# A change to a kernel

A Trainium2 kernel in raw Bass. Each change is traced through the code before it is run; then its result is given, and at the end why.

## The inputs

From the reference program:

~~~python
kernel_name = 'mk_lm_tower_d2_tok_ids512_r4_0f3d0c'
~~~

The reference program's inputs, by name, type and shape:

~~~text
x: int32 [4, 512]
L0_tok_emb_table: float32 [16, 89]
L0_tok_proj_w: float32 [528, 39]
L0_tok_proj_b: float32 [39]
L0_attn_W_q: float32 [8, 128, 64]
L0_attn_W_k: float32 [8, 128, 64]
L0_attn_W_v: float32 [8, 128, 64]
L0_attn_W_o: float32 [8, 64, 128]
L0_ffn_router_w: float32 [128, 4]
L0_ffn_router_b: float32 [4]
L0_ffn_enc_w1: float32 [4, 128, 256]
L0_ffn_enc_b1: float32 [4, 256]
L0_ffn_enc_w2: float32 [4, 256, 256]
L0_ffn_enc_b2: float32 [4, 256]
L0_ffn_enc_g: float32 [4, 256]
L0_ffn_enc_beta: float32 [4, 256]
L0_ffn_attn_in_w: float32 [4, 256, 768]
L0_ffn_attn_in_b: float32 [4, 768]
L0_ffn_attn_out_w: float32 [4, 256, 256]
L0_ffn_attn_out_b: float32 [4, 256]
L0_ffn_lstm_wi_f: float32 [4, 256, 1024]
L0_ffn_lstm_wh_f: float32 [4, 256, 1024]
L0_ffn_lstm_b_f: float32 [4, 1024]
L0_ffn_lstm_wi_b: float32 [4, 256, 1024]
L0_ffn_lstm_wh_b: float32 [4, 256, 1024]
L0_ffn_lstm_b_b: float32 [4, 1024]
L0_ffn_sig_w1: float32 [4, 512, 256]
L0_ffn_sig_b1: float32 [4, 256]
L0_ffn_sig_w2: float32 [4, 256, 256]
L0_ffn_sig_b2: float32 [4, 256]
L0_ffn_tan_w1: float32 [4, 512, 256]
L0_ffn_tan_b1: float32 [4, 256]
L0_ffn_tan_w2: float32 [4, 256, 256]
L0_ffn_tan_b2: float32 [4, 256]
L0_ffn_dec_w1: float32 [4, 256, 256]
L0_ffn_dec_b1: float32 [4, 256]
L0_ffn_dec_w2: float32 [4, 256, 128]
L0_ffn_dec_b2: float32 [4, 128]
L0_ffn_dec_g: float32 [4, 128]
L0_ffn_dec_beta: float32 [4, 128]
L1_attn_A_log: float32 [64]
L1_attn_B_mat: float32 [64, 128]
L1_attn_C_mat: float32 [128, 64]
L1_attn_D_vec: float32 [128]
L1_attn_dt_w: float32 [1, 128]
L1_attn_dt_b: float32 [1]
L1_attn_gamma: float32 [128]
L1_attn_beta: float32 [128]
L1_ffn_W1: float32 [128, 128]
L1_ffn_b1: float32 [128]
L1_ffn_W2: float32 [128, 128]
L1_ffn_b2: float32 [128]
~~~

## The kernel

This version passes the check below. Parts that the changes do not touch are left out, as marked.

~~~python
import concourse.bass as bass
from concourse import mybir
from contextlib import ExitStack
import numpy as np
F32 = mybir.dt.float32
BF16 = mybir.dt.bfloat16
I32 = mybir.dt.int32
ALU = mybir.AluOpType
ACT = mybir.ActivationFunctionType
AX = mybir.AxisListType
P = 128
B, S, D = 4, 512, 128
TOK = B * S
TILES = TOK // P
BT = S // P
# ... lines 16 to 22 left out
AH, ADK = 8, 64
E, DM, NH, DH = 4, 256, 16, 16
KH = DM // P
G4 = 4 * DM
NST = 64
def columns(*widths):
    at, out = 0, {}
# ... lines 30 to 34 left out
ATT, ATT_W = columns(("aow", KH * DM), ("wi", 2 * KH * G4))
# ... lines 36 to 38 left out
BLOCKS = G4 // P
# ... lines 40 to 45 left out
        def _(dve):
            for s in signals[0::4]:
                dve.sem_clear(s)
        @block.scalar
        def _(act):
            for s in signals[1::4]:
                act.sem_clear(s)
        @block.tensor
        def _(pe):
            for s in signals[2::4]:
                pe.sem_clear(s)
        @block.sync
        def _(sp):
            for s in signals[3::4]:
                sp.sem_clear(s)
class Core:
    def __init__(self, nc, ctx):
        self.nc, self.ctx = nc, ctx
# ... lines 64 to 69 left out
    def sb(self, ctx, name, shape, dt=F32):
        return ctx.enter_context(self.nc.sbuf_tensor(name, shape, dt))
    def sems(self, tag, names):
        made = [self.stage.enter_context(self.nc.semaphore(f"{tag}_{n}")) for n in names.split()]
        self.made += made
        return made
    def run(self, stage, d):
        self.made = []
# ... lines 78 to 80 left out
def embed(core, d):
    nc = core.nc
    half = BF // 2 * VOCAB
    with ExitStack() as ctx:
# ... lines 85 to 102 left out
        loaded, zeroed, placed, cast, hot, dft_done, squared, summed, mag_ready, enc_done, enc_ready, h_done, h_kept = \
# ... lines 104 to 106 left out
            def _(sp):
                for dst, src in ((ids_fr, d["ids_frames"]), (vocab_row, d["vocab_row"]), (dft, d["dft"]),
                                 (vocab_col, d["vocab_col"]), (proj, d["proj_w"]), (up, d["upsample"]),
                                 (core.ident, d["ident"])):
                    sp.dma_start(dst[:], src).then_inc(loaded, 16)
                sp.dma_start(ids_tok[:], d["ids"].partition_broadcast(VOCAB)).then_inc(loaded, 16)
                sp.wait_ge(zeroed, 3)
                sp.dma_start(table[:, 0:D_EMB], d["emb_table"]).then_inc(placed, 16)
                sp.dma_start(bias[:, D_EMB:D], d["proj_b"].unsqueeze(0)).then_inc(placed, 16)
# ... lines 116 to 164 left out
            def _(act):
                for part in range(2):
                    for n in range(2):
                        act.wait_ge(dft_done, 2 * part + n + 1)
                        nc.scalar.activation(sq[:, part, n * half:(n + 1) * half],
                                             core.bank[2 * part + n][0:N_FREQ, 0:half],
                                             ACT.Square).then_inc(squared, 1)
                act.wait_ge(summed, 1)
                nc.scalar.activation(mag[:].rearrange("p f v -> p (f v)"), power[:], ACT.Sqrt).then_inc(mag_ready, 1)
# ... lines 174 to 200 left out
            def _(act):
                act.wait_ge(var_done, 1)
                nc.scalar.activation(std[:], var[:], ACT.Sqrt).then_inc(std_done, 1)
                for g in range(4):
                    act.wait_ge(turned, g + 1)
                    nc.scalar.activation(core.xT[:, g * 512:(g + 1) * 512], core.bank[g][:], ACT.Copy).then_inc(kept, 1)
            @block.tensor
            def _(pe):
                for t in range(TILES):
                    pe.wait_ge(normed, t + 1)
                    last = nc.tensor.transpose(core.bank[t // 4][:, (t % 4) * P:(t % 4 + 1) * P], core.xn[:, t],
                                               core.ident[:])
                    if t % 4 == 3:
                        last.then_inc(turned, 1)
def causal_attention(core, d):
# ... lines 216 to 222 left out
    with ExitStack() as ctx:
# ... lines 224 to 230 left out
        pT = core.sb(ctx, "apT", [P, 2, 5, S])
# ... lines 232 to 253 left out
        with nc.Block() as block:
            @block.sync
            def _(sp):
                sp.dma_start(w[:], d["attn_w"]).then_inc(loaded, 16)
                for half in range(2):
                    for part in range(2):
                        rows = slice(half * ADK, (half + 1) * ADK)
                        sp.dma_start(fold[rows, part, 0], d["ident"][part * ADK:(part + 1) * ADK]).then_inc(loaded, 16)
                        sp.dma_start(fold[rows, part, 1], d["causal"][part * ADK:(part + 1) * ADK]).then_inc(loaded, 16)
                sp.wait_ge(loaded, 9 * 16)
            @block.tensor
            def _(pe):
# ... lines 266 to 277 left out
                def score(u):
# ... lines 279 to 282 left out
                    lo, hi = qt * P, (qt + 1) * P
                    for head in range(2):
                        rows = slice(head * ADK, (head + 1) * ADK)
                        nc.tensor.matmul(bank[SCORE_BANKS[u % 2][head]][:, 0:hi], qT[rows, n, b * S + lo:b * S + hi],
                                         kT[rows, n, b * S:b * S + hi], start=True, stop=False)
                    for part in range(2):
                        for head in range(2):
                            rows = slice(head * ADK, (head + 1) * ADK)
# ... lines 291 to 293 left out
                def turn(pair, piece):
# ... lines 295 to 305 left out
                    for head in range(2):
                        for kt in range(BT):
# ... lines 308 to 310 left out
                            for qt in range(kt, BT):
                                lo = at + (qt - kt) * P
# ... lines 313 to 315 left out
                def values(pair):
# ... lines 317 to 319 left out
                    for kt in (0, 1, 3, 2):
# ... lines 321 to 327 left out
                        for head in range(2):
                            piece, at = turned_at(head, kt)
# ... lines 330 to 463 left out
def router(core, d):
    nc = core.nc
    with ExitStack() as ctx:
# ... lines 467 to 475 left out
        with nc.Block() as block:
            @block.sync
            def _(sp):
                sp.dma_start(rw[:], d["router_w"]).then_inc(loaded, 16)
                sp.dma_start(rb[:], d["router_b"].partition_broadcast(P)).then_inc(loaded, 16)
            @block.tensor
            def _(pe):
                pe.wait_ge(loaded, 32)
                for t in range(TILES):
                    last = nc.tensor.matmul(core.bank[0][:, t * E:(t + 1) * E], core.xT[:, t * P:(t + 1) * P], rw[:],
                                            start=True, stop=True)
                last.then_inc(logits_mm, 1)
            @block.vector
            def _(dve):
# ... lines 490 to 493 left out
                nc.vector.tensor_tensor(logit[:], core.bank[0][:, 0:TILES * E].rearrange("p (t e) -> p t e", e=E),
                                        rb[:].unsqueeze(1).broadcast_to([P, TILES, E]), ALU.add).then_inc(step, 1)
# ... lines 496 to 498 left out
                nc.vector.tensor_tensor(shifted[:], logit[:], wide(top[:]), ALU.subtract).then_inc(shifted_ready, 1)
# ... lines 500 to 504 left out
                nc.vector.tensor_tensor(core.route[:], ex[:], wide(inv[:]), ALU.mult)
            @block.scalar
# ... lines 507 to 512 stand in the diff
        steps = E * B
        w = core.sb(ctx, "ew", [P, 2, ENC_W])
        cols = core.sb(ctx, "ecols", [P, 2, COLS_W])
        rows = core.sb(ctx, "erows", [P, 2, 2, 2, DM])
# ... lines 517 to 523 left out
        parts = core.sb(ctx, "eparts", [P, 2, 2, 3, KH, S], BF16)
        vx = core.sb(ctx, "evx", [P, 2, BT, NH, DH + 1])
        stats = core.sb(ctx, "estats", [P, BT, 6])
        mv = core.sb(ctx, "emv", [P, BT, 2])
# ... lines 528 to 533 stand in the diff
                  "vmm vkept")
        ew1_in, ew2_in, qkv_in, vectors_in = (core.sems("ee", f"{n}0 {n}1") for n in ("ew1", "ew2", "qkv", "vec"))
        part1, part2, part3, rested = (core.sems("ee", f"{n}q {n}k") for n in ("p1", "p2", "p3", "rest"))
        qk_out = [core.sems("ee", "qout0 qout1"), core.sems("ee", "kout0 kout1")]
        vx_out = core.sems("ee", "vout0 vout1")
        def weight(s, name, part, lo, n):
            width = {"ew1": DM, "ew2": DM, "qkv": 3 * DM}[name]
            at = ENC[name] + part * width + lo
            return w[:, s // B % 2, at:at + n]
        def col(s, name, part):
# ... lines 544 to 546 left out
            def _(dve):
                nc.vector.memset(vx[:], 1.0)
        with nc.Block() as block:
            @block.sync
            def _(sp):
                def load_expert(e):
                    half = e % 2
                    for lo, hi, signal in ((0, ENC["ew2"], ew1_in), (ENC["ew2"], ENC["qkv"], ew2_in),
                                           (ENC["qkv"], ENC_W, qkv_in)):
                        sp.dma_start(w[:, half, lo:hi], d["w_encode"][e, :, lo:hi]).then_inc(signal[half], 16)
                        if lo == 0:
                            sp.dma_start(cols[:, half], d["cols"][e]).then_inc(vectors_in[half], 16)
                            for n, name in enumerate(("eb2", "vb")):
                                for twice in range(2):
                                    sp.dma_start(rows[:, half, n, twice], d["rows"][e, ROWS[name]:ROWS[name] + DM]
                                                 .partition_broadcast(P)).then_inc(vectors_in[half], 16)
                def store_part(b, side, part):
                    sp.wait_ge((part1, part2, part3)[part][side], b + 1)
                    sp.dma_start(d["qk"][b, side, part].rearrange("(c p) n -> p c n", p=P),
                                 parts[:, b % 2, side, part]).then_inc(qk_out[side][b % 2], 16)
                def store_later_parts(b):
# ... lines 568 to 575 stand in the diff
                    if b > 0:
                        store_later_parts(b - 1)
                    sp.wait_ge(v_kept, 2 * b + 2)
                    sp.dma_start(d["vx"][b], vx[:, b % 2].rearrange("p t h r -> p (t h r)")
# ... lines 580 to 590 stand in the diff
                    if b > 0:
                        pe.wait_ge(h1_kept, 2 * b)
# ... lines 593 to 718 left out
            def _(act):
# ... lines 720 to 729 left out
                def first_part(b, side):
# ... lines 731 to 733 left out
                    nc.scalar.activation(parts[:, b % 2, side, 0], qk[:, side], ACT.Copy).then_inc(part1[side], 1)
                def second_parts(b):
                    for side in (1, 0):
                        act.wait_ge(rested[side], b + 1)
                        nc.scalar.activation(parts[:, b % 2, side, 1], rest[:, side], ACT.Copy
                                             ).then_inc(part2[side], 1)
                relu(0)
                root(0)
                for b in range(steps):
# ... lines 743 to 755 left out
                    for c in range(KH):
                        act.wait_ge(qk_mm, 4 * b + KH + c + 1)
                        if b > 0:
                            act.wait_ge(rested[0], b)
# ... lines 760 to 762 left out
                second_parts(steps - 1)
PAIRS = ((0, 0), (0, 1), (0, 2), (1, 0), (1, 1), (2, 0))
# ... lines 765 to 793 stand in the diff
                  "oturned inverted on onturned oTkept amm akept zmm zkept")
        qk_in = core.sems("ba", "qkin0 qkin1")
        vx_in = core.sems("ba", "vxin0 vxin1")
# ... lines 797 to 803 stand in the diff
        PRODUCTS_IN_STEP = (1, 2, 1, 2, 1, 2, 1, 2, 1, 2, 1)
        LAST_STEP = HEADS + 6
# ... lines 806 to 816 left out
        def product_bank(slab, n):
            return bank[LATE_BANKS[n % len(LATE_BANKS)] if slab == SLABS - 1 else 7]
# ... lines 819 to 822 left out
        with nc.Block() as block:
            @block.sync
            def _(sp):
                def load_heads(slab, half):
                    heads = slice(half * NH // 2, (half + 1) * NH // 2)
                    for side, dst in ((0, qp), (1, kp)):
                        for n, pair in enumerate(PAIRS):
# ... lines 830 to 833 left out
                                 ).then_inc(vx_in[slab % 2], 16)
                def load_out_weights(e):
# ... lines 836 to 848 stand in the diff
                load_out_weights(0)
                load_columns(0)
                for way in range(2):
                    load_in_weights(0, way)
                for slab in range(SLABS + 1):
                    if 0 < slab < SLABS:
                        sp.wait_ge(scored_t, BT * NH * slab)
                        load_heads(slab, 1)
                    if slab >= 2:
                        store_products(slab - 2, 1)
                        if (slab - 2) % B == B - 1 and slab < SLABS:
# ... lines 860 to 862 left out
                    if slab < SLABS - 1:
                        if slab > 0:
                            sp.wait_ge(valued, NH * slab)
                        load_values(slab + 1)
                        sp.wait_ge(scored_t, BT * NH * slab + BT * NH // 2)
# ... lines 868 to 875 stand in the diff
                        store_products(slab - 1, 0)
# ... lines 877 to 886 stand in the diff
                    h = j % NH
                    if qt == 0 and h % (NH // 2) == 0:
# ... lines 889 to 891 left out
                    nc.tensor.matmul(bank[qt % 2][:], qp[0:KROWS, h, qt * P:(qt + 1) * P], kp[0:KROWS, h],
                                     start=True, stop=True).then_inc(scored, 1)
                def turn_maxima(j):
                    pe.wait_ge(part3, j + 1)
# ... lines 896 to 901 left out
                def score_t(j, kt):
# ... lines 903 to 907 left out
                    nc.tensor.matmul(bank[2 + n % 3][:], kp[:, h, kt * P:(kt + 1) * P], qp[:, h], start=True,
                                     stop=True).then_inc(scored_t, 1)
# ... lines 910 to 921 left out
                def turn_values(slab, qt):
# ... lines 923 to 931 left out
                    last.then_inc(o_turned, 1)
# ... lines 933 to 953 left out
                def product(slab, n, k):
                    way, block = divmod(n, BLOCKS)
                    if k == 0:
                        held = len(LATE_BANKS) if slab == SLABS - 1 else 1
                        if n == 0:
                            pe.wait_ge(a_kept, KH * (slab + 1))
                        elif n >= held:
# ... lines 961 to 968 stand in the diff
                pe.wait_ge(zeroed, 3)
                for j in range(LAST_STEP):
                    slab, at = turned_in(j)
                    made, first, end = products_of(j)
# ... lines 973 to 1020 left out
            def _(dve):
                def largest(j, qt):
                    dve.wait_ge(scored, BT * j + qt + 1)
                    if j >= NH and qt == 0:
                        dve.wait_ge(part3, j - NH + 1)
                    nc.vector.tensor_reduce(negmax[:, j % NH, qt:qt + 1], bank[qt % 2][:], AX.X, ALU.max,
                                            negate=True).then_inc(maxed, 1)
                def divide(slab, qt):
                    heads = turn_bank(slab, qt)[:].rearrange("p (h r) -> p h r", r=32)
                    dve.wait_ge(o_turned, BT * slab + qt + 1)
# ... lines 1031 to 1037 left out
                def keep_product(slab, n):
                    way, block = divmod(n, BLOCKS)
                    dve.wait_ge(z_mm, NH * slab + n + 1)
                    if n == 0 and slab % B == 0:
# ... lines 1042 to 1048 stand in the diff
                nc.vector.tensor_copy(ident16[:], core.ident[:]).then_inc(zeroed, 1)
                nc.vector.memset(bank[6][:], 0.0).then_inc(zeroed, 1)
                for j in range(LAST_STEP + 1):
                    slab, at = turned_in(j)
                    earlier, first_before, end_before = products_of(j - 1)
                    made, first, end = products_of(j)
# ... lines 1055 to 1077 left out
            def _(pool):
                def split(j):
                    negated = negmax[:, j % NH]
                    parts = [maxparts[:, j % 2, :, n] for n in range(3)]
# ... lines 1082 to 1096 left out
            def _(act):
# ... lines 1098 to 1144 left out
                keep_values(SLABS * 4 - 1)
                for k in range(KH):
                    keep_divided(SLABS - 1, k)
# ... lines 1148 to 1154 stand in the diff
UNITS = KH * 2 * B
PE_STEPS = 4
HS_STEPS = 32
TURN = 2 * HS_STEPS
def recurrence(core, d):
    nc, bank = core.nc, core.bank
# ... lines 1161 to 1172 stand in the diff
        gate = core.sb(ctx, "lgate", [P, chains, 3, UNITS])
        gc = core.sb(ctx, "lgc", [P, chains, 2, UNITS])
        prod = core.sb(ctx, "lprod", [P, chains, 2, UNITS])
        tc = core.sb(ctx, "ltc", [P, chains, UNITS])
        state = core.sb(ctx, "lstate", [P, chains, 2, KH, 4, ROWS_OF_8])
        width = chains * 2 * KH * 4 * ROWS_OF_8
        whole = state[:].bitcast(BF16)
        top = whole.rearrange("p x e k m (r two) -> p x e k m r two", two=2)[:, :, :, :, :, :, 1]
        def part_of_state(x, m):
            at = x * 2 * KH * 4 * ROWS_OF_8 + m * ROWS_OF_8
            return bass.AP(state[:].tensor, at, [[width, P], [4 * ROWS_OF_8, KH], [KH * 4 * ROWS_OF_8 + B, 2], [1, B]])
# ... lines 1184 to 1188 left out
        def four(name):
            return core.sems("ls", " ".join(f"{name}{x}" for x in range(chains)))
        (made, turned, paired, summed, gated, multiplied, celled, tanhed, stated, rest1, ready, placed) = (
            four(n) for n in ("made", "turned", "paired", "summed", "gated", "multiplied", "celled", "tanhed", "stated", "rest1",
# ... lines 1193 to 1256 stand in the diff
                with pe.Fori(0, S // PE_STEPS) as turn:
                    for i in range(PE_STEPS):
                        for x, (way, g) in enumerate(CHAINS):
                            pe.wait_ge(ready[x], PE_STEPS * turn + i + 1)
                            for k in range(KH):
                                for n in range(PARTS):
                                    for e in range(2):
                                        for q in range(QUARTERS):
# ... lines 1265 to 1269 left out
                            last.then_inc(made[x], 1)
            @block.vector
            def _(dve):
                def turn_products(x, t):
                    dve.wait_ge(made[x], t + 1)
                    nc.vector.transpose(tz[:, x].rearrange("p (n w) -> p n w", w=SLOT)[:, :, 0:32],
                                        bank[x][:, 0:256].rearrange("p (n c) -> p n c", n=BLOCKS)).then_inc(turned[x], 1)
                def sum_pairs(x, t):
                    dve.wait_ge(placed[x], t + 1)
                    dve.wait_ge(turned[x], t + 1)
                    rows = tz[:, x].rearrange("p (n m r) -> p m n r", n=BLOCKS, r=ROWS_OF_8)
                    nc.vector.tensor_tensor(half[:, x], rows[:, 1:3], rows[:, 3:5], ALU.add).then_inc(paired[x], 1)
# ... lines 1282 to 1300 left out
                def last_of_state(x, t):
                    dve.wait_ge(rest1[x], t + 2)
                    nc.vector.tensor_tensor(part_of_state(x, 3), part_of_state(x, 2), top_of_state(x, 2), ALU.subtract
                                            ).then_inc(ready[x], 1)
# ... lines 1305 to 1321 left out
            def _(act):
                def gates(x, t):
                    act.wait_ge(summed[x], t + 1)
                    nc.scalar.activation(gate[:, x], z[:, x, 0:3], ACT.Sigmoid)
                    nc.scalar.activation(gc[:, x, 0], z[:, x, 3], ACT.Tanh).then_inc(gated[x], 1)
                def tanh_cell(x, t):
                    act.wait_ge(celled[x], t + 2)
                    nc.scalar.activation(tc[:, x], gc[:, x, 1], ACT.Tanh).then_inc(tanhed[x], 1)
                for t in range(S):
                    for x in range(chains):
                        tanh_cell((x - 1) % chains, t + (x - 1) // chains)
                        gates(x, t)
# ... lines 1334 to 1339 stand in the diff
                    out = hs[:, way, i // HS_STEPS % 2, :, 8 * g:8 * g + 8, at]
                    return nc.gpsimd.tensor_tensor(out.rearrange("p k (e b) -> p k e b", e=2), units(gate[:, x, 2]),
                                                   units(tc[:, x]), ALU.mult)
                def place_input(x, i):
# ... lines 1344 to 1361 stand in the diff
            @block.sync
            def _(sp):
                def both(way, steps):
                    for x, (w, g) in enumerate(CHAINS):
                        if w == way:
                            sp.wait_ge(placed[x], steps)
                def store_and_load(turn, more):
                    for c in range(TURN // ZX_STEPS):
                        for way in range(2):
                            if more or c < 2:
                                both(way, TURN * turn + ZX_STEPS * (c + 1))
                                load_zx(sp, way, TURN // ZX_STEPS * turn + (c + 2), c % 2)
# ... lines 1374 to 1379 stand in the diff
                for way in range(2):
                    for buf in range(2):
                        sp.wait_ge(hs_out[way][buf], 16 * (S // TURN) + 1)
    core.lstm.close()
def experts_after(core, d):
    nc, bank = core.nc, core.bank
    STEPS = E * B
    Y_BANK = 2
    with ExitStack() as ctx:
        w = core.sb(ctx, "cw", [P, 2, POST_W])
        cols = core.sb(ctx, "ccols", [P, 2, COLS_W])
        rows = core.sb(ctx, "crows", [P, 2, 3 * D])
# ... lines 1392 to 1406 left out
        (hid_mm, hid_kept, gate_mm, gate_kept, product, d1_mm, d1_kept, y_mm,
         y_kept, weighted, stats_done, mv_done, var_done, std_done, rstd_done, normed, gained, shifted, summed
         ) = core.sems(
# ... lines 1410 to 1626 left out
            def _(sp):
                for dst, src in ((bT, d["B_T"]), (dtw, d["dt_w"]), (alog, d["A_log"]), (cT, d["C_T"]),
                                 (dtb, d["dt_b"].partition_broadcast(P)), (drow, d["D_vec"].partition_broadcast(P)),
                                 (gamma, d["gamma"].partition_broadcast(P)), (beta, d["beta"].partition_broadcast(P))):
                    sp.dma_start(dst[:], src).then_inc(loaded, 16)
# ... lines 1632 to 1651 left out
            def _(act):
                act.wait_ge(loaded, 8 * 16)
                nc.scalar.activation(a[:], alog[:], ACT.Exp).then_inc(a_exp, 1)
                for p in range(PAIRS):
                    act.wait_ge(dt_mm, 2 * p + 2)
                    nc.scalar.activation(sig[:, p], bank[p][:], ACT.Sigmoid, bias=dtb[:, 0:1]).then_inc(sig_done, 1)
                act.wait_ge(a_ready, 1)
                for p in range(PAIRS):
                    act.wait_ge(dt_done, p + 1)
                    nc.scalar.activation(da[:, p], dt[:, p], ACT.Exp, scale=nega[:, 0:1]).then_inc(da_done, 1)
                act.wait_ge(var_done, 1)
                nc.scalar.activation(std[:], var[:], ACT.Sqrt).then_inc(std_done, 1)
# ... lines 1664 to 1722 left out
            def _(sp):
                for dst, src in ((w, d["mix_w"]), (keep, d["tril_T"]), (b1, d["mix_b1"]),
                                 (b2, d["mix_b2"].partition_broadcast(P))):
                    sp.dma_start(dst[:], src).then_inc(loaded, 16)
            @block.vector
            def _(dve):
                dve.wait_ge(loaded, 64)
                nc.vector.tensor_tensor(wm[:], w[:], keep[:].unsqueeze(1).broadcast_to([P, 2, P]), ALU.mult
                                        ).then_inc(masked, 1)
                nc.vector.tensor_tensor(hb[:], core.h[:], b2[:].unsqueeze(1).broadcast_to([P, TILES, D]), ALU.add
                                        ).then_inc(biased, 1)
                dve.wait_ge(biased, 1)
                for b in range(B):
                    dve.wait_ge(mm2, b + 1)
                    nc.vector.tensor_tensor(core.h[:, b * BT:(b + 1) * BT],
                                            bank[4 + b][:].rearrange("p (t d) -> p t d", d=D),
                                            hb[:, b * BT:(b + 1) * BT], ALU.add)
            @block.tensor
            def _(pe):
                pe.wait_ge(masked, 1)
                for b in range(B):
                    nc.tensor.matmul(bank[b][:], wm[:, 0], core.xT[:, b * S:(b + 1) * S], start=True,
                                     stop=True).then_inc(mm1, 1)
                for b in range(B):
                    pe.wait_ge(acted, b + 1)
                    for t in range(BT):
                        last = nc.tensor.matmul(bank[4 + b][:, t * D:(t + 1) * D], act_out[:, b, t * P:(t + 1) * P],
                                                wm[:, 1], start=True, stop=True)
                    last.then_inc(mm2, 1)
            @block.scalar
            def _(act):
                act.wait_ge(loaded, 64)
                for b in range(B):
                    act.wait_ge(mm1, b + 1)
                    nc.scalar.activation(act_out[:, b], bank[b][:], ACT.Gelu, bias=b1[:, 0:1]).then_inc(acted, 1)
# ... lines 1758 to 1762 left out
        def _(sp):
            sp.dma_start(d["out"].rearrange("(t p) d -> p t d", p=P), core.h[:]).then_inc(stored, 16)
            sp.wait_ge(stored, 16)
def pack(x, **w):
# ... lines 1767 to 1774 left out
    def rows(a):
# ... lines 1776 to 1819 left out
    wh = n.stack([permute_gates(spread(ff["lstm_wh_" + c])) for c in "fb"])
    wh = wh.reshape(2, E // 2, 2, KH, P, BLOCKS, 4, 32)
# ... lines 1822 to 1834 left out
def build(nc, d):
    with ExitStack() as ctx:
        core = Core(nc, ctx)
# ... lines 1838 to 1843 stand in the diff
        core.run(store, d)
PHASES = [
# ... lines 1846 to 1871 left out
~~~

## The check

Each version is built for the chip and then run in the instruction-level simulator with its race detector on. The run must end, and the outputs must be finite and agree with the reference within bounds. A version can fail by a data race, a semaphore race, a deadlock, NaN or inf, wrong values, a read of memory that it has not written, or a refusal by the build. The simulator fills memory that was never written with NaN and refuses most reads of bytes that still belong to an earlier tile.

## Change 1, to the kernel above

~~~diff
--- before.py
+++ after.py
@@ -507,6 +507,8 @@
             def _(act):
                 act.wait_ge(shifted_ready, 1)
                 nc.scalar.activation(ex[:], shifted[:], ACT.Exp).then_inc(ex_ready, 1)
+PARTS = 3
+PIECES, PIECE = 2 * (E // 2) * KH, 2 * G4
 def experts_encode(core, d):
     nc, bank = core.nc, core.bank
     with ExitStack() as ctx:
@@ -528,6 +530,11 @@
         var = core.sb(ctx, "evar", [P, BT])
         std = core.sb(ctx, "estd", [P, BT])
         rstd = core.sb(ctx, "erstd", [P, BT])
+        wh = core.sb(ctx, "ewh", [P, 2, PIECE])
+        wh_rest = core.sb(ctx, "ewhrest", [P, PIECE])
+        wh_parts = core.sb(ctx, "ewhparts", [P, 2, PARTS, PIECE], BF16)
+        wh_part1, wh_rested, wh_part2, wh_part3 = core.sems("ee", "whp1 whrested whp2 whp3")
+        wh_in, wh_out = (core.sems("ee", f"{n}0 {n}1") for n in ("whin", "whout"))
         (qbs_done, h1_mm, h1_kept, h2_mm, h2_kept, stats_done, mv_done, var_done, std_done, rstd_done, normed,
          hn_turned, hT_kept, qk_mm, q_kept, k_kept, v_mm, v_kept) = core.sems(
             "ee", "qbs h1mm h1kept h2mm h2kept stats mv var std rstd normed hnturned hTkept qkmm qkept kkept "
@@ -568,8 +575,16 @@
                     for side in (1, 0):
                         for part in (1, 2):
                             store_part(b, side, part)
+                def load_piece(i):
+                    sp.dma_start(wh[:, i % 2], d["wh"][:, i * PIECE:(i + 1) * PIECE]).then_inc(wh_in[i % 2], 16)
+                def store_piece(i):
+                    sp.wait_ge(wh_part3, i + 1)
+                    sp.dma_start(d["wh_parts"][:, i * PARTS * PIECE:(i + 1) * PARTS * PIECE],
+                                 wh_parts[:, i % 2].rearrange("p n c -> p (n c)")).then_inc(wh_out[i % 2], 16)
                 load_expert(0)
                 load_expert(1)
+                for i in range(2):
+                    load_piece(i)
                 for b in range(steps):
                     for side in (1, 0):
                         store_part(b, side, 0)
@@ -580,11 +595,32 @@
                                  ).then_inc(vx_out[b % 2], 16)
                     if b % B == B - 1 and b // B + 2 < E:
                         load_expert(b // B + 2)
+                    if b % 2 == 1:
+                        store_piece(b // 2)
+                        if b // 2 + 2 < PIECES:
+                            load_piece(b // 2 + 2)
                 store_later_parts(steps - 1)
                 for parity in range(2):
+                    sp.wait_ge(wh_out[parity], PIECES // 2 * 16)
                     for side in range(2):
                         sp.wait_ge(qk_out[side][parity], steps // 2 * 48)
                     sp.wait_ge(vx_out[parity], steps // 2 * 16)
+            @block.gpsimd
+            def _(pool):
+                for i in range(PIECES):
+                    parts_of = [wh_parts[:, i % 2, n] for n in range(PARTS)]
+                    pool.wait_ge(wh_in[i % 2], 16 * (i // 2 + 1))
+                    if i >= 2:
+                        pool.wait_ge(wh_out[i % 2], 16 * (i // 2))
+                    nc.gpsimd.tensor_copy(parts_of[0], wh[:, i % 2]).then_inc(wh_part1, 1)
+                    pool.wait_ge(wh_part1, i + 1)
+                    if i > 0:
+                        pool.wait_ge(wh_part3, i)
+                    nc.gpsimd.tensor_tensor(wh_rest[:], wh[:, i % 2], parts_of[0], ALU.subtract).then_inc(wh_rested, 1)
+                    pool.wait_ge(wh_rested, i + 1)
+                    nc.gpsimd.tensor_copy(parts_of[1], wh_rest[:]).then_inc(wh_part2, 1)
+                    pool.wait_ge(wh_part2, i + 1)
+                    nc.gpsimd.tensor_tensor(parts_of[2], wh_rest[:], parts_of[1], ALU.subtract).then_inc(wh_part3, 1)
             @block.tensor
             def _(pe):
                 def encode1(b):
@@ -765,29 +801,36 @@
 KROWS = len(PAIRS) * DH
 RING = 8
 ZX_STEPS = 16
+SLABS = E * B
 def experts_attend(core, d):
     nc, bank = core.nc, core.bank
     core.lstm = core.ctx.enter_context(ExitStack())
-    core.wh = core.sb(core.lstm, "wh", [P, 2 * E * KH * G4])
-    (wh_in,) = core.sems("ba", "whin")
+    core.parts = core.sb(core.lstm, "lparts", [P, PIECES * PARTS * PIECE], BF16)
+    core.zx_first = core.sb(core.lstm, "lzxfirst", [P, 2, SLABS, BLOCKS, ZX_STEPS])
+    core.zx_second = core.sb(core.lstm, "lzxsecond", [P, 2, SLABS, BLOCKS, ZX_STEPS])
+    core.z_last = core.lstm.enter_context(nc.semaphore("ls_zlast"))
+    parts_in, zx_first_in = core.sems("ba", "partsin zxfirst")
+    RING_END = RING * BT * S * 2
     with ExitStack() as ctx:
-        w = core.sb(ctx, "bw", [P, ATT_W])
+        w = core.sb(ctx, "bw", [P, ATT_W - KH * G4])
+        wi = (core.zx_first[:, 0].rearrange("p g n t -> p (g n t)"), w[:, ATT["wi"]:])
         cols = core.sb(ctx, "bcols", [P, COLS_W])
-        qp = core.sb(ctx, "bqp", [KROWS + 3, NH, S], BF16)
-        kp = core.sb(ctx, "bkp", [KROWS + 3, NH, S], BF16)
+        qp, kp = (core.parts[0:KROWS + 3, RING_END + n * NH * S:RING_END + (n + 1) * NH * S].rearrange(
+            "p (h s) -> p h s", h=NH) for n in range(2))
         vx = core.sb(ctx, "bvx", [P, 2, BT, NH, DH + 1])
-        pT = core.wh[:].rearrange("p (r t s) -> p r t s", r=RING, t=BT)
+        pT = core.parts[:, 0:RING_END].bitcast(F32).rearrange("p (r t s) -> p r t s", r=RING, t=BT)
         negmax = core.sb(ctx, "bnegmax", [P, NH, BT])
         maxparts = core.sb(ctx, "bmaxparts", [P, 2, BT, 3], BF16)
         rest = core.sb(ctx, "brest", [P, BT])
         ident16 = core.sb(ctx, "bident", [P, P], BF16)
-        o = core.sb(ctx, "bo", [P, 4, S])
+        o = core.zx_first[:, 1].rearrange("p g n t -> p (g n t)").rearrange("p (c s) -> p c s", c=4)
         inv = core.sb(ctx, "binv", [P, BT, NH])
         on = core.xn[:, 0:BT * NH * DH // D].rearrange("p t d -> p (t d)").rearrange(
             "p (t h r) -> p t h r", t=BT, h=NH)
         oT = core.xT[:, 0:KH * S].rearrange("p (k n) -> p k n", k=KH)
         aT = core.xT[:, KH * S:2 * KH * S].rearrange("p (k n) -> p k n", k=KH)
-        zs = core.sb(ctx, "bzs", [P, 2, S // ZX_STEPS, BLOCKS, ZX_STEPS])
+        zs = (core.sb(ctx, "bzs", [P, S // ZX_STEPS, BLOCKS, ZX_STEPS]),
+              core.zx_second[:].rearrange("p w g n t -> p (w g) n t"))
         (zeroed, scored, maxed, part1, part2, part3, rested, rows_mm, rows_kept, scored_t, exped, valued,
          o_kept, o_turned, inverted, on_done, on_turned, oT_kept, a_mm, a_kept, z_mm, z_kept) = core.sems(
             "ba", "zeroed scored maxed part1 part2 part3 rested rowsmm rowskept scoredt exped valued okept "
@@ -797,7 +840,6 @@
         z_stored = core.sems("ba", "zstored0 zstored1")
         out_w_in, cols_in = core.sems("ba", "outw cols")
         wi_in = core.sems("ba", "wi0 wi1")
-        SLABS = E * B
         HEADS = SLABS * NH
         HEADS_IN = 2 * len(PAIRS) * 16
         TURN_AT, PRODUCTS_AT = 6, 11
@@ -836,13 +878,29 @@
                     sp.dma_start(w[:, 0:ATT["wi"]], d["w_attend"][e, :, 0:ATT["wi"]]).then_inc(out_w_in, 16)
                 def load_in_weights(e, way):
                     lo, hi = (ATT["wi"] + (way + n) * KH * G4 for n in range(2))
-                    sp.dma_start(w[:, lo:hi], d["w_attend"][e, :, lo:hi]).then_inc(wi_in[way], 16)
+                    sp.dma_start(wi[way], d["w_attend"][e, :, lo:hi]).then_inc(wi_in[way], 16)
                 def load_columns(e):
                     sp.dma_start(cols[:], d["cols"][e]).then_inc(cols_in, 16)
                 def store_products(slab, way):
                     sp.wait_ge(z_kept, NH * slab + BLOCKS * (way + 1))
-                    sp.dma_start(d["zx"][way, slab // B, slab % B], zs[:, way].rearrange("p c n t -> p (c n t)")
-                                 ).then_inc(z_stored[way], 16)
+                    sp.dma_start(d["zx"][way, slab // B, slab % B], zs[way][:].rearrange("p c n t -> p (c n t)")
+                                 ).then_inc(core.z_last if (slab, way) == (SLABS - 1, 1) else z_stored[way], 16)
+                def load_parts(lo, hi):
+                    sp.dma_start(core.parts[:, lo:hi], d["wh_parts"][:, lo:hi]).then_inc(parts_in, 16)
+                def load_first_products(way):
+                    chunk = (0, S // ZX_STEPS - 1)[way]
+                    at = chunk * ZX_STEPS * BLOCKS
+                    sp.wait_ge(z_stored[way], 16 * (SLABS - 1))
+                    for e in range(E):
+                        blocks = min(B, SLABS - 1 - e * B)
+                        sp.dma_start(core.zx_first[:, way, e * B:e * B + blocks].rearrange("p g n t -> p g (n t)"),
+                                     d["zx"][way, e, 0:blocks, :, at:at + ZX_STEPS * BLOCKS].rearrange("b p n -> p b n")
+                                     ).then_inc(zx_first_in, 16)
+                def copy_first_products(way):
+                    chunk = (0, S // ZX_STEPS - 1)[way]
+                    sp.wait_ge(z_kept, NH * (SLABS - 1) + BLOCKS * (way + 1))
+                    sp.dma_start(core.zx_first[:, way, SLABS - 1].rearrange("p n t -> p (n t)"),
+                                 zs[way][:, chunk].rearrange("p n t -> p (n t)")).then_inc(zx_first_in, 16)
                 load_heads(0, 0)
                 load_values(0)
                 load_heads(0, 1)
@@ -868,8 +926,16 @@
                         load_heads(slab + 1, 0)
                     if slab > 0:
                         if slab == SLABS:
+                            sp.wait_ge(scored_t, BT * NH * SLABS)
+                            load_parts(RING_END, PIECES * PARTS * PIECE)
+                            sp.wait_ge(valued, NH * SLABS - BT)
+                            load_parts(0, RING_END // 2)
                             sp.wait_ge(valued, NH * SLABS)
-                            sp.dma_start(core.wh[:], d["wh"]).then_inc(wh_in, 16)
+                            load_parts(RING_END // 2, RING_END)
+                            sp.wait_ge(o_turned, BT * SLABS)
+                            load_first_products(1)
+                            copy_first_products(0)
+                            load_first_products(0)
                         if slab % B == 0 and slab < SLABS:
                             sp.wait_ge(a_mm, KH * slab)
                             load_out_weights(slab // B)
@@ -877,10 +943,11 @@
                         if slab % B == 0 and slab < SLABS:
                             sp.wait_ge(z_mm, NH * (slab - 1) + BLOCKS)
                             load_in_weights(slab // B, 0)
+                copy_first_products(1)
                 store_products(SLABS - 1, 1)
-                for way in range(2):
-                    sp.wait_ge(z_stored[way], 16 * SLABS)
-                sp.wait_ge(wh_in, 16)
+                sp.wait_ge(z_stored[0], 16 * SLABS)
+                sp.wait_ge(parts_in, 3 * 16)
+                sp.wait_ge(zx_first_in, 2 * (E + 1) * 16)
             @block.tensor
             def _(pe):
                 def score(j, qt):
@@ -961,8 +1028,8 @@
                             pe.wait_ge(z_kept, NH * slab + n - held + 1)
                         if block == 0 and slab % B == 0:
                             pe.wait_ge(wi_in[way], 16 * (slab // B + 1))
-                    at = ATT["wi"] + (way * KH + k) * G4 + block * P
-                    last = nc.tensor.matmul(product_bank(slab, n)[:], w[:, at:at + P], aT[:, k], start=k == 0,
+                    at = k * G4 + block * P
+                    last = nc.tensor.matmul(product_bank(slab, n)[:], wi[way][:, at:at + P], aT[:, k], start=k == 0,
                                             stop=k == KH - 1)
                     if k == KH - 1:
                         last.then_inc(z_mm, 1)
@@ -1042,7 +1109,7 @@
                         dve.wait_ge(cols_in, 16 * (slab // B + 1))
                     if block == 0 and slab > 0:
                         dve.wait_ge(z_stored[way], 16 * slab)
-                    nc.vector.tensor_scalar(zs[:, way, :, block],
+                    nc.vector.tensor_scalar(zs[way][:, :, block],
                                             product_bank(slab, n)[:].rearrange("p (c t) -> p c t", t=ZX_STEPS),
                                             cols[:, COLS["lb"] + n:COLS["lb"] + n + 1], None, ALU.add).then_inc(z_kept, 1)
                 nc.vector.memset(kp[KROWS:KROWS + 3], 1.0).then_inc(zeroed, 1)
@@ -1148,7 +1215,6 @@
                 for m in range(KH):
                     keep_projected(SLABS - 1, m)
 CHAINS = ((0, 0), (1, 0), (0, 1), (1, 1))
-PARTS = 3
 QUARTERS = 4
 ROWS_OF_8 = 8
 SLOT = 40
@@ -1161,12 +1227,9 @@
     chains = len(CHAINS)
     pairs = E // 2
     with ExitStack() as ctx:
-        region = core.wh
-        parts = core.sb(ctx, "lparts", [P, 2, pairs, KH, PARTS, 2, QUARTERS, 256], BF16)
-        zx = region[:, 0:2 * 2 * E * B * ZX_STEPS * BLOCKS].rearrange(
-            "p (w f g n t) -> p w f g n t", w=2, f=2, g=E * B, t=ZX_STEPS)
-        hs = region[:, 2 * E * KH * G4 // 2:2 * E * KH * G4 // 2 + 2 * 2 * KH * E * B * HS_STEPS].rearrange(
-            "p (w f k g t) -> p w f k g t", w=2, f=2, k=KH, g=E * B)
+        parts = core.parts[:].rearrange("p (w g k n e q c) -> p w g k n e q c", w=2, g=pairs, k=KH, n=PARTS, e=2, q=QUARTERS)
+        zx = (core.zx_first, core.zx_second)
+        hs = core.sb(ctx, "lhs", [P, 2, 2, KH, E * B, HS_STEPS])
         tz = core.sb(ctx, "ltz", [P, chains, BLOCKS * SLOT])
         half = core.sb(ctx, "lhalf", [P, chains, 2, BLOCKS, ROWS_OF_8])
         z = core.sb(ctx, "lz", [P, chains, 4, UNITS])
@@ -1193,64 +1256,17 @@
                               "ready", "placed"))
         zx_in = [core.sems("ls", "zxin00 zxin01"), core.sems("ls", "zxin10 zxin11")]
         hs_out = [core.sems("ls", "hsout00 hsout01"), core.sems("ls", "hsout10 hsout11")]
-        part1, rested, part2, part3 = core.sems("ls", "part1 rested part2 part3")
+        (zeroed,) = core.sems("ls", "zeroed")
+        core.made.append(core.z_last)
         def load_zx(sp, way, c, buf):
             first = c * ZX_STEPS if way == 0 else c * -ZX_STEPS + (S - ZX_STEPS)
-            sp.dma_start(zx[:, way, buf].rearrange("p g n t -> p g (n t)"),
+            sp.dma_start(zx[buf][:, way].rearrange("p g n t -> p g (n t)"),
                          d["zx"][way].rearrange("e b p n -> p (e b) n")[:, :, bass.ds(first * BLOCKS, ZX_STEPS * BLOCKS)]
                          ).then_inc(zx_in[way][buf], 16)
         def store_hs(sp, way, c, buf):
             first = c * HS_STEPS if way == 0 else c * -HS_STEPS + (S - HS_STEPS)
             sp.dma_start(d["hs"][way].rearrange("k e b p t -> p (k e b) t")[:, :, bass.ds(first, HS_STEPS)],
                          hs[:, way, buf].rearrange("p k g t -> p (k g) t")).then_inc(hs_out[way][buf], 16)
-        PIECES = 2 * pairs * KH
-        def piece(i):
-            return region[:, i * 2048:(i + 1) * 2048]
-        def part(i, n):
-            way, g, k = i // (pairs * KH), i // KH % pairs, i % KH
-            return parts[:, way, g, k, n].rearrange("p e q n -> p (e q n)")
-        with nc.Block() as block:
-            @block.scalar
-            def _(act):
-                for i in range(PIECES + 1):
-                    if i < PIECES:
-                        nc.scalar.activation(part(i, 0), piece(i), ACT.Copy).then_inc(part1, 1)
-                    if i > 0:
-                        act.wait_ge(rested, i)
-                        nc.scalar.activation(part(i - 1, 1), piece(i - 1), ACT.Copy).then_inc(part2, 1)
-            @block.vector
-            def _(dve):
-                for i in range(PIECES + 1):
-                    if i < PIECES:
-                        dve.wait_ge(part1, i + 1)
-                        nc.vector.tensor_tensor(piece(i), piece(i), part(i, 0), ALU.subtract).then_inc(rested, 1)
-                    if i > 0:
-                        dve.wait_ge(part2, i)
-                        nc.vector.tensor_tensor(part(i - 1, 2), piece(i - 1), part(i - 1, 1), ALU.subtract
-                                                ).then_inc(part3, 1)
-            @block.gpsimd
-            def _(pool):
-                for tile in (state, gate, gc, tc, prod):
-                    nc.gpsimd.memset(tile[:], 0.0)
-                for x in range(chains):
-                    pool.sem_inc(gated[x], 1)
-                    if x != 3:
-                        pool.sem_inc(multiplied[x], 1)
-                        pool.sem_inc(celled[x], 1)
-                        pool.sem_inc(tanhed[x], 1)
-                    if x < 2:
-                        pool.sem_inc(stated[x], 1)
-                        pool.sem_inc(rest1[x], 1)
-                        pool.sem_inc(ready[x], 1)
-                for way in range(2):
-                    for buf in range(2):
-                        pool.sem_inc(hs_out[way][buf], 1)
-            @block.sync
-            def _(sp):
-                for way in range(2):
-                    sp.wait_ge(part3, (way + 1) * PIECES // 4)
-                    for c in range(2):
-                        load_zx(sp, way, c, c)
         with nc.Block() as block:
             @block.tensor
             def _(pe):
@@ -1334,6 +1350,22 @@
                 tanh_cell(3, S - 1)
             @block.gpsimd
             def _(pool):
+                for tile in (state, gate, gc, tc, prod):
+                    nc.gpsimd.memset(tile[:], 0.0).then_inc(zeroed, 1)
+                pool.wait_ge(zeroed, 5)
+                for x in range(chains):
+                    pool.sem_inc(gated[x], 1)
+                    if x != 3:
+                        pool.sem_inc(multiplied[x], 1)
+                        pool.sem_inc(celled[x], 1)
+                        pool.sem_inc(tanhed[x], 1)
+                    if x < 2:
+                        pool.sem_inc(stated[x], 1)
+                        pool.sem_inc(rest1[x], 1)
+                        pool.sem_inc(ready[x], 1)
+                for way in range(2):
+                    for buf in range(2):
+                        pool.sem_inc(hs_out[way][buf], 1)
                 def keep_state(x, i):
                     way, g = CHAINS[x]
                     at = i % HS_STEPS if way == 0 else HS_STEPS - 1 - i % HS_STEPS
@@ -1344,18 +1376,18 @@
                     way, g = CHAINS[x]
                     at = i % ZX_STEPS if way == 0 else ZX_STEPS - 1 - i % ZX_STEPS
                     rows = tz[:, x].rearrange("p (n w) -> p n w", n=BLOCKS)[:, :, 32:32 + ROWS_OF_8]
-                    nc.gpsimd.tensor_copy(rows, zx[:, way, i // ZX_STEPS % 2, 8 * g:8 * g + 8, :, at].rearrange(
+                    nc.gpsimd.tensor_copy(rows, zx[i // ZX_STEPS % 2][:, way, 8 * g:8 * g + 8, :, at].rearrange(
                         "p r n -> p n r")).then_inc(placed[x], 1)
-                with pool.Fori(0, S // TURN) as turn:
-                    for i in range(TURN):
-                        for x, (way, g) in enumerate(CHAINS):
-                            if i % ZX_STEPS == 0 and g == 0:
-                                pool.wait_ge(zx_in[way][i // ZX_STEPS % 2], 32 * turn + 16 * (i // (2 * ZX_STEPS)) + 16)
-                            if i % HS_STEPS == 1 and g == 0:
-                                pool.wait_ge(hs_out[way][i // HS_STEPS], 16 * turn + 1)
-                            pool.wait_ge(tanhed[x], TURN * turn + i + 1)
-                            keep_state(x, (i - 1) % TURN)
-                            place_input(x, i)
+                for t in range(S):
+                    for x, (way, g) in enumerate(CHAINS):
+                        if t % ZX_STEPS == 0 and g == 0 and t > 0:
+                            chunk = t // ZX_STEPS
+                            pool.wait_ge(zx_in[way][chunk % 2], 16 * ((chunk + 1) // 2))
+                        if t % HS_STEPS == 1 and g == 0:
+                            pool.wait_ge(hs_out[way][t // HS_STEPS % 2], 16 * (t // TURN) + 1)
+                        pool.wait_ge(tanhed[x], t + 1)
+                        keep_state(x, (t - 1) % TURN)
+                        place_input(x, t)
                 for x in range(chains):
                     pool.wait_ge(tanhed[x], S + 1)
                     keep_state(x, TURN - 1).then_inc(placed[x], 1)
@@ -1374,6 +1406,9 @@
                             if c % 2 == 1:
                                 both(way, TURN * turn + ZX_STEPS * (c + 1) + 1)
                                 store_hs(sp, way, 2 * turn + c // 2, c // 2)
+                sp.wait_ge(core.z_last, 16)
+                for way in range(2):
+                    load_zx(sp, way, 1, 1)
                 with sp.Fori(0, S // TURN - 1) as turn:
                     store_and_load(turn, True)
                 store_and_load(S // TURN - 1, False)
@@ -1838,6 +1873,7 @@
         d["zx"] = nc.dram_tensor("zx", (2, E, B, P, S * BLOCKS), F32, kind="Internal").ap()
         d["qk"] = nc.dram_tensor("qk", (E * B + 1, 2, 3, DM, S), BF16, kind="Internal").ap()
         d["vx"] = nc.dram_tensor("vx", (E * B, P, BT * NH * (DH + 1)), F32, kind="Internal").ap()
+        d["wh_parts"] = nc.dram_tensor("wh_parts", (P, PIECES * PARTS * PIECE), BF16, kind="Internal").ap()
         d["hs"] = nc.dram_tensor("hs", (2, KH, E, B, P, S), F32, kind="Internal").ap()
         for phase in PHASES:
             core.run(phase, d)
~~~

### Trace

1. Hunks in order.
- PARTS, PIECES = 2·2·2 = 8 and PIECE = 2048 become early globals.
- Encode: tiles wh, wh_rest, wh_parts; semaphores whp1, whrested, whp2, whp3, whin0/1, whout0/1.
- Encode SP and a new gpsimd body: load d["wh"] by pieces, split into three bf16 parts, store to d["wh_parts"].
- Attend: core.parts, zx_first, zx_second, z_last; qp, kp, pT, o, wi[0], zs[1] become views of them.
- Attend SP: loads of parts and first products; the store of (15,1) signals z_last.
- PE and DVE: weights through wi[way], products through zs[way].
- Recurrence: the splitting block goes; memsets and pre-increments move into the main block's pool; the pool loop is unrolled; zx_in thresholds change; SP waits z_last before chunk 1.
- build: DRAM tensor wh_parts.

2. Encode ring. Does load_piece(2) overwrite wh[0] too early? SP at b=1 runs store_piece(0), whose `sp.wait_ge(wh_part3, i + 1)` needs 1. The last read of wh[0] is the subtraction signalling wh_rested, and pool waits `wh_rested, i + 1` before the rest. So the read is over. Middle, b=7: store 3, load 5 into slot 1, wh_part3 ≥ 4. Last, b=15: store 7, and 9 < 8 is false. Eight stores, four per parity; the final `PIECES // 2 * 16` = 64 agrees.

3. wh_parts and wh_rest. Piece 2 writes wh_parts[0] after wh_out[0] ≥ 16; piece 6 after 48, three stores. wh_rest is rewritten at piece i after wh_part3 ≥ i, and the two readers of the previous value precede that count through wh_part2. Reads of a prior output each have a semaphore wait, which the Trainium skill's GpSimd page asks for only across cores. Each wh_in parity has one DMA in flight, since load i+2 follows wh_part3 ≥ i+1, so no count can be met by a mixture. SP waits on pool, and pool, besides its own counts, only on loads and stores that SP issues after waiting for earlier pieces at most: no cycle between the two. All operands are SBUF, legal for GpSimd. Whether lines 593 to 718 hold another gpsimd body is left out.

4. Layout. Store i covers i·6144 + n·2048 + c. The recurrence view "(w g k n e q c)" has e·q·c = 2·4·256 = 2048, n = 3, and (w,g,k) = i. The old `part(i, n)` used the same order. Total 49152 bf16, as declared in build.

5. Space. Attend before: 65536 + 18432 + 32768 + 8704 + 8192 + 32768 = 166400 bytes among the changed tiles and vx; after: 98304 + 32768 + 10240 + 8704 + 16384 = 166400. No growth. Recurrence falls from 163840 to 98304 + 32768 + 16384 = 147456. Encode grows by 16384 + 8192 + 24576 = 49152; its visible tiles are moderate, but lines 517 to 523 are left out, so the total cannot be formed.

6. Views. RING_END = 8·4·512·2 = 32768; qp is 32768 to 40960, kp 40960 to 49152, ending exactly at the tile. pT is 65536 bytes viewed as F32, offset 0, 16384 elements = 8·4·512. wi[0] is 16·8·16 = 2048 = KH·G4, and w's remainder 2560 − 512 = 2048. The new `at = k * G4 + block * P` drops the way term, matching a view that begins at each way. zs[1] is 32·8·16, o is 4·512. Legal shapes throughout.

7. Can load_parts hit live scores? The qp/kp half waits scored_t ≥ 4·16·16 = 1024; matmuls complete in program order and score of a head precedes its score_t, so every read is over. Elements 0 to 16384 are ring slots 0 to 3; at valued ≥ 252, heads 248 to 251 are finished and 252 to 255 belong in slots 4 to 7, taking the slot as head mod 8 (that indexing is left out). The other half waits valued ≥ 256.

8. zx_first against its aliases. Way 1 is o: `sp.wait_ge(o_turned, BT * SLABS)` needs 64, which is after the last transpose read. Way 0 is wi[0]: copy_first_products(0) waits z_kept ≥ 240 + 8, so all way-0 products of slab 15 have left PE; load_first_products(0) follows it. DRAM: z_stored[way] ≥ 240 proves slabs 0 to 14 landed. Stores (14,1) and (14,0) were issued before these waits. Blocks for e = 3 are min(4, 3) = 3; slab 15 comes from zs. Chunks 0 and 31 equal the old load_zx starts 0 and 496.

9. Does SP stall there? keep_product(15, 8) needs z_stored[1] ≥ 240, satisfied by the store at the head of iteration 16. PE needs no later load. Then zx_first_in = 2·(4+1)·16 = 160, parts_in = 48, z_stored[0] = 256: all reached.

10. The store of (15,1) may still be running when the stage ends. It reads zx_second, held by core.lstm, and writes d["zx"]. `sp.wait_ge(core.z_last, 16)` precedes load_zx into zx_second, and all later DRAM reads are on SP behind it. z_last is not in attend's made list and is appended to recurrence's, so it is not cleared midway.

11. zx_in thresholds. Chunk 0 sits in zx_first with no signal. Chunk 1: zx_in[1] ≥ 16, its first load. Chunk 2: zx_in[0] ≥ 16, also first. Chunk 3: 32 on [1]; chunk 31: 256 on [1], sixteen odd chunks. Agreement. hs_out at t = 1 and 33 wants 1; at t = 65, 17: as before. The last keep_state closes placed at 513.

12. Do other engines touch state, gate, gc, tc or prod before the memsets, now that the block boundary is gone? PE waits ready, ACT waits summed or celled. For x < 2 the ready pre-increment is the last of its group; for x = 2 the visible chain reaches back toward tanhed[2]; for x = 3 toward gated[3]. All pre-increments follow `pool.wait_ge(zeroed, 5)`. The DVE waits in lines 1282 to 1300 are left out, but the printed pre-increments are what their first trips must consume.

13. Could a real increment stand in for a pre-increment? gated[0] by ACT needs summed, made, ready[0]; ready[0] is incremented after gated[0], multiplied[0], celled[0], tanhed[0] and rest1[0]. For x = 2 tanhed[2] comes after its other three. hs_out's pre-increments precede every placed increment, hence every store. Counts are ordered.

14. Forecast: a pass. No fault was met. The riskiest access is chunk 1 loaded over the source of the still-running last store, closed by `sp.wait_ge(core.z_last, 16)`; next is the merged initialisation, closed by the zeroed wait. Residual doubt rests on encode's space and the hidden DVE lines.

Verdict before the run: it passes the check (chance of passing: 80 in 100).

### Result

The version passed the check. It also gave the right result on a Trainium2 chip.

## Why change 1 passed

A near version read memory that it had not written, or went out of bounds:

~~~text
RuntimeError: Attempt to read data for sbuf tensor bzs (id: 88) accessed memory that's potentially conflicting with
  - ltz (line 71, 
~~~

From that version to this one (the hunks that bear on the fault; 3 others are left out):

~~~diff
--- before.py
+++ after.py
@@ -808,5 +808,6 @@
     core.parts = core.sb(core.lstm, "lparts", [P, PIECES * PARTS * PIECE], BF16)
     core.zx_first = core.sb(core.lstm, "lzxfirst", [P, 2, SLABS, BLOCKS, ZX_STEPS])
-    core.z_last = [core.lstm.enter_context(nc.semaphore(f"ls_zlast{way}")) for way in range(2)]
+    core.zx_second = core.sb(core.lstm, "lzxsecond", [P, 2, SLABS, BLOCKS, ZX_STEPS])
+    core.z_last = core.lstm.enter_context(nc.semaphore("ls_zlast"))
     parts_in, zx_first_in = core.sems("ba", "partsin zxfirst")
     RING_END = RING * BT * S * 2
@@ -829,5 +830,6 @@
         oT = core.xT[:, 0:KH * S].rearrange("p (k n) -> p k n", k=KH)
         aT = core.xT[:, KH * S:2 * KH * S].rearrange("p (k n) -> p k n", k=KH)
-        zs = core.sb(ctx, "bzs", [P, 2, S // ZX_STEPS, BLOCKS, ZX_STEPS])
+        zs = (core.sb(ctx, "bzs", [P, S // ZX_STEPS, BLOCKS, ZX_STEPS]),
+              core.zx_second[:].rearrange("p w g n t -> p (w g) n t"))
         (zeroed, scored, maxed, part1, part2, part3, rested, rows_mm, rows_kept, scored_t, exped, valued,
          o_kept, o_turned, inverted, on_done, on_turned, oT_kept, a_mm, a_kept, z_mm, z_kept) = core.sems(
@@ -882,6 +884,6 @@
                 def store_products(slab, way):
                     sp.wait_ge(z_kept, NH * slab + BLOCKS * (way + 1))
-                    sp.dma_start(d["zx"][way, slab // B, slab % B], zs[:, way].rearrange("p c n t -> p (c n t)")
-                                 ).then_inc(z_stored[way] if slab < SLABS - 1 else core.z_last[way], 16)
+                    sp.dma_start(d["zx"][way, slab // B, slab % B], zs[way][:].rearrange("p c n t -> p (c n t)")
+                                 ).then_inc(core.z_last if (slab, way) == (SLABS - 1, 1) else z_stored[way], 16)
                 def load_parts(lo, hi):
                     sp.dma_start(core.parts[:, lo:hi], d["wh_parts"][:, lo:hi]).then_inc(parts_in, 16)
@@ -944,4 +946,5 @@
                 copy_first_products(1)
                 store_products(SLABS - 1, 1)
+                sp.wait_ge(z_stored[0], 16 * SLABS)
                 sp.wait_ge(parts_in, 3 * 16)
                 sp.wait_ge(zx_first_in, 2 * (E + 1) * 16)
@@ -1226,5 +1229,5 @@
     with ExitStack() as ctx:
         parts = core.parts[:].rearrange("p (w g k n e q c) -> p w g k n e q c", w=2, g=pairs, k=KH, n=PARTS, e=2, q=QUARTERS)
-        zx = (core.zx_first, core.sb(ctx, "lzx", [P, 2, E * B, BLOCKS, ZX_STEPS]))
+        zx = (core.zx_first, core.zx_second)
         hs = core.sb(ctx, "lhs", [P, 2, 2, KH, E * B, HS_STEPS])
         tz = core.sb(ctx, "ltz", [P, chains, BLOCKS * SLOT])
@@ -1404,6 +1407,6 @@
                                 both(way, TURN * turn + ZX_STEPS * (c + 1) + 1)
                                 store_hs(sp, way, 2 * turn + c // 2, c // 2)
+                sp.wait_ge(core.z_last, 16)
                 for way in range(2):
-                    sp.wait_ge(core.z_last[way], 16)
                     load_zx(sp, way, 1, 1)
                 with sp.Fori(0, S // TURN - 1) as turn:
~~~

The easiest place to break is the end of the attend stage, where a store of slab 15 may still be reading its buffer when the next stage hands those bytes out.

Way 1's last store signals `core.z_last`, which attend does not wait for. Its source, `core.zx_second[:].rearrange(...)`, belongs to `core.lstm`, so the bytes stay allocated. Their first new writer, `load_zx(sp, way, 1, 1)`, follows `sp.wait_ge(core.z_last, 16)`. Way 0's source `bzs` does die with `ctx`, but `sp.wait_ge(z_stored[0], 16 * SLABS)` requires 256, so all sixteen stores finish first.

The near version kept both ways in `zs = core.sb(ctx, "bzs", [P, 2, ...])`, signalled both last stores on `core.z_last[way]`, and waited for them only in the recurrence. Nothing in the printed attend code held `bzs` until those reads ended. The message names a read of `bzs` against `ltz`, a recurrence tile. The reader is likely one of the two last stores; the message does not say which.

The deciding rule is the one behind the message: the simulator refuses most reads of bytes that a later tile has since written. The code's lifetimes decide it. The DMA page of the Trainium skill adds that only the full completion count shows a DMA is done.

The trace in hindsight. Step 10 decided it: the last way 1 store reads `zx_second`, "held by core.lstm", and `core.z_last` is waited for before reuse. The sums of 166400, 147456 and 49152 bytes, and the counts 240, 248, 160 and 256, recount correctly.

Way 0 is covered thinly: step 9 records "z_stored[0] = 256" as reachable, without saying that this wait keeps `bzs` alive until its last store ends. For the last stores, step 14 credits the `z_last` wait alone.

Step 7 rested on unprinted ring indexing and an unprinted score order; steps 12 and 13 rested partly on hidden DVE waits. The pass settles encode's space and finds no fault in those waits in the simulator; the chip run gave the right result.

To carry over. When a change moves the wait for a stage's last DMA store into the next stage, check that the store's source tile belongs to a scope that outlives the stage, and that every store whose source does not is waited for at its full count before the scope closes.
